# A change to a kernel

A Trainium2 kernel in Tile for eight cores. Each change is traced through the code before it is run; then its result is given, and at the end why.

## The inputs

From the reference program:

~~~python
kernel_name = 'mk_macaron_d2_jaxref_r8_dedac5'
~~~

The reference program's inputs, by name, type and shape, before any split over the cores:

~~~text
L0_attn_x: bfloat16 [16, 512, 128]
L0_attn_Wq: bfloat16 [128, 128]
L0_attn_Wk: bfloat16 [128, 32]
L0_attn_Wv: bfloat16 [128, 32]
L0_attn_Wo: bfloat16 [128, 128]
L0_ffn_Win: bfloat16 [128, 64]
L0_ffn_bin_: bfloat16 [64]
L0_ffn_W1: bfloat16 [64, 16]
L0_ffn_b1: bfloat16 [64, 16]
L0_ffn_W2: bfloat16 [64, 16]
L0_ffn_b2: bfloat16 [64]
L0_ffn_Wout: bfloat16 [64, 128]
L0_ffn_bout: bfloat16 [128]
L1_attn_W_toP: bfloat16 [128, 64]
L1_attn_W_U: bfloat16 [128, 64, 4]
L1_attn_W_F: bfloat16 [128, 64]
L1_attn_W_V: bfloat16 [64, 4]
L1_attn_W_lam: bfloat16 [64, 64]
L1_attn_B_mat: bfloat16 [64, 64]
L1_attn_C_mat: bfloat16 [64, 64]
L1_attn_W_fromP: bfloat16 [64, 128]
L1_ffn_gate_w: bfloat16 [8, 128]
L1_ffn_w1: bfloat16 [8, 128, 512]
L1_ffn_w2: bfloat16 [8, 512, 128]
~~~

## The kernel

This version passes the check below.

~~~python
import numpy as np
import concourse.bass as bass
from concourse import mybir
from concourse.kernels.custom_comms.mesh import tile_mesh_allgather_device
F32 = mybir.dt.float32
F16 = mybir.dt.float16
BF = mybir.dt.bfloat16
AF = mybir.ActivationFunctionType
OP = mybir.AluOpType
AX = mybir.AxisListType
P = 128
NB = 2
NT = 7
NIT = 6
def input_shard_spec():
    return {"L0_attn_x": (("core_a", "core_b", "hbm"), None, None)}
def _consts():
    p = np.arange(P)
    t = np.arange(512, dtype=np.float32)
    inv = 1.0 / 10000.0 ** (np.arange(4, dtype=np.float32) / 4.0)
    fr = t[None, :] * inv[(p % 8) % 4][:, None]
    ident = np.eye(P)
    upper = (p[:, None] < p[None, :]).astype(np.float32)
    ones = np.ones((P, P))
    iota1 = np.tile(np.repeat(np.arange(1, P + 1), 2)[None, :], (P, 1))
    h = np.concatenate([ident, upper, ones, iota1, np.cos(fr), np.sin(fr)], axis=1).astype(np.float16)
    hm = ((p[:, None] % 32) // 8 == np.arange(4)[None, :]).astype(np.float32)
    gm = (p[:, None] // 32 == np.arange(4)[None, :]).astype(np.float32)
    grid = np.concatenate(
        [np.repeat((np.arange(1, NT + 1) / 8.0 * 8.0 ** (-it)), 8) for it in range(NIT)]
    )
    f = np.concatenate([hm, np.full((P, 4), -0.5), gm, np.tile(grid[None, :], (P, 1))], axis=1).astype(np.float32)
    return h, f
def kernel(tc, ins, outs):
    nc = tc.nc
    out = outs[0]
    ch, cf = _consts()
    ch_d = nc.inline_tensor(ch, name="consth")
    cf_d = nc.inline_tensor(cf, name="constf")
    with (
        nc.allow_low_precision("fp16 operands"),
        tc.sbuf_pool(name="w", bufs=1) as wp,
        tc.sbuf_pool(name="wk", bufs=2) as wk,
        tc.psum_pool(name="big", bufs=2) as pbig,
        tc.psum_pool(name="acc", bufs=4) as pacc,
    ):
        X = [wp.tile([P, 4, P], F32, name=f"X{n}") for n in range(NB)]
        xin = [wp.tile([P, 4, P], BF, name=f"xin{n}") for n in range(NB)]
        for n in range(NB):
            nc.sync.dma_start(out=xin[n][:], in_=ins["L0_attn_x"][n].rearrange("(b p) d -> p b d", p=P))
        CH = wp.tile([P, ch.shape[1]], F16, name="CH")
        nc.sync.dma_start(out=CH[:], in_=ch_d[:, :])
        CF = wp.tile([P, cf.shape[1]], F32, name="CF")
        nc.sync.dma_start(out=CF[:], in_=cf_d[:, :])
        ident = CH[:, 0:128]
        upper = CH[:, 128:256]
        ones = CH[:, 256:384]
        iota2 = CH[:, 384:640]
        cosT = CH[:, 640:1152]
        sinT = CH[:, 1152:1664]
        hmask = CF[:, 0:4]
        mhalf = CF[:, 4:8]
        gmask = CF[:, 8:12]
        grid = [CF[:, 12 + 56 * it:12 + 56 * (it + 1)] for it in range(NIT)]
        def load(name, shape, src, eng=None):
            t = wp.tile(shape, BF, name=name)
            (eng or nc.sync).dma_start(out=t[:], in_=src)
            return t
        I = ins
        Win = load("Win", [P, 64], I["L0_ffn_Win"][:, :])
        W1b = load("W1b", [P, 1024], I["L0_ffn_W1"][:, :].flatten().partition_broadcast(P))
        W18 = load("W18", [8, P], I["L0_ffn_W1"][:, :].flatten().rearrange("(c p) -> c p", p=P))
        b18 = load("b18", [8, P], I["L0_ffn_b1"][:, :].flatten().rearrange("(c p) -> c p", p=P))
        W28 = load("W28", [8, P], I["L0_ffn_W2"][:, :].flatten().rearrange("(c p) -> c p", p=P))
        bin8 = load("bin8", [8, 8], I["L0_ffn_bin_"][:].rearrange("(c m) -> c m", m=8))
        b2c = load("b2c", [64, 1], I["L0_ffn_b2"][:].unsqueeze(1))
        Wout = load("Wout", [64, P], I["L0_ffn_Wout"][:, :])
        bout = load("bout", [1, P], I["L0_ffn_bout"][:].unsqueeze(0))
        WoutR = wp.tile([P, 8, P], BF, name="WoutR")
        for m in range(8):
            nc.sync.dma_start(
                out=WoutR[16 * m:16 * m + 16, :, :],
                in_=I["L0_ffn_Wout"][:, :].rearrange("(c m) d -> m c d", m=8)[m:m + 1].broadcast_to([16, 8, P]),
            )
        Wq = load("Wq", [P, 16, 8], I["L0_attn_Wq"][:, :].rearrange("d (h e) -> d h e", e=8))
        Wk = load("Wk", [P, 4, 8], I["L0_attn_Wk"][:, :].rearrange("d (h e) -> d h e", e=8))
        Wv = load("Wv", [P, 32], I["L0_attn_Wv"][:, :])
        Wo = load("Wo", [P, P], I["L0_attn_Wo"][:, :])
        gw = load("gw", [8, P], I["L1_ffn_gate_w"][:, :])
        WtoP = load("WtoP", [P, 64], I["L1_attn_W_toP"][:, :])
        WU = load("WU", [P, 64, 4], I["L1_attn_W_U"][:, :, :])
        WVb = load("WVb", [P, 64, 4], I["L1_attn_W_V"][:, :].flatten().partition_broadcast(P).rearrange("p (a b) -> p a b", b=4))
        Wlam = wp.tile([P, 64], BF, name="Wlam")
        nc.sync.dma_start(out=Wlam[64:128, :], in_=I["L1_attn_W_lam"][:, :])
        Bm = load("Bm", [64, 64], I["L1_attn_B_mat"][:, :])
        Cm = load("Cm", [64, 64], I["L1_attn_C_mat"][:, :])
        Wfp = load("Wfp", [64, P], I["L1_attn_W_fromP"][:, :])
        w1 = wp.tile([P, 8, 512], BF, name="w1")
        w2 = wp.tile([P, 32, P], BF, name="w2")
        for g in range(4):
            nc.sync.dma_start(out=w1[:, 2 * g:2 * g + 2, :], in_=I["L1_ffn_w1"][2 * g:2 * g + 2].rearrange("e d f -> d e f"))
        for g in range(4):
            nc.sync.dma_start(out=w2[:, 8 * g:8 * g + 8, :], in_=I["L1_ffn_w2"][2 * g:2 * g + 2].rearrange("e (t p) d -> p (e t) d", p=P))
        for n in range(NB):
            nc.vector.tensor_copy(out=X[n][:], in_=xin[n][:])
        A = wp.tile([P, 64, 16], F16, name="A")
        nc.vector.tensor_tensor(out=A[:], in0=Win[:].unsqueeze(2).broadcast_to([P, 64, 16]),
                                in1=W1b[:].rearrange("p (m h) -> p m h", h=16), op=OP.mult)
        bias8 = wp.tile([8, 2, P], F32, name="bias8")
        nc.vector.tensor_tensor(out=bias8[:, 0, :].rearrange("p (m h) -> p m h", h=16),
                                in0=bin8[:].unsqueeze(2).broadcast_to([8, 8, 16]),
                                in1=W18[:].rearrange("p (m h) -> p m h", h=16), op=OP.mult)
        nc.vector.tensor_tensor(out=bias8[:, 0, :], in0=bias8[:, 0, :], in1=b18[:], op=OP.add)
        nc.vector.tensor_scalar(out=bias8[:, 1, :], in0=W28[:], scalar1=0.5, scalar2=None, op0=OP.mult)
        i32f = wp.tile([8, 8], F32, name="i32f")
        nc.vector.tensor_copy(out=i32f[:], in_=ident[0:8, 0:8])
        pb = pacc.tile([P, 16], F32, name="pb", tag="acc")
        nc.tensor.transpose(pb[:, 0:8], bias8[:, 0, :], i32f[:])
        nc.tensor.transpose(pb[:, 8:16], bias8[:, 1, :], i32f[:])
        fcol = wp.tile([P, 16], F32, name="fcol")
        nc.vector.tensor_copy(out=fcol[:], in_=pb[:])
        W2o = wp.tile([P, 8, P], F16, name="W2o")
        for c in range(8):
            nc.vector.tensor_scalar(out=W2o[:, c, :], in0=WoutR[:, c, :], scalar1=fcol[:, 8 + c:9 + c], scalar2=None, op0=OP.mult)
        pr = pacc.tile([1, P], F32, name="pr", tag="acc")
        nc.tensor.matmul(pr[:], lhsT=b2c[:], rhs=Wout[:], start=True, stop=True)
        brow = wp.tile([1, 4, P], F16, name="brow")
        brf = wp.tile([1, P], F32, name="brf")
        nc.vector.tensor_tensor(out=brf[:], in0=pr[:], in1=bout[:], op=OP.add)
        nc.vector.tensor_scalar(out=brow[:], in0=brf[:].unsqueeze(1).broadcast_to([1, 4, P]), scalar1=0.5, scalar2=None, op0=OP.mult)
        Wqr = wp.tile([P, 16, 8], BF, name="Wqr")
        nc.gpsimd.tensor_scalar(out=Wqr[:, :, 0:4], in0=Wq[:, :, 4:8], scalar1=-1.0, scalar2=None, op0=OP.mult)
        nc.gpsimd.tensor_copy(out=Wqr[:, :, 4:8], in_=Wq[:, :, 0:4])
        Wkp = wp.tile([P, 4, 4, 8], BF, name="Wkp")
        nc.gpsimd.tensor_copy(out=Wkp[:], in_=Wk[:].unsqueeze(2).broadcast_to([P, 4, 4, 8]))
        Wkr = wp.tile([P, 16, 8], BF, name="Wkr")
        Wkp16 = Wkp[:].rearrange("p a b c -> p (a b) c")
        nc.gpsimd.tensor_scalar(out=Wkr[:, :, 0:4], in0=Wkp16[:, :, 4:8], scalar1=-1.0, scalar2=None, op0=OP.mult)
        nc.gpsimd.tensor_copy(out=Wkr[:, :, 4:8], in_=Wkp16[:, :, 0:4])
        VA = [wp.tile([P, 4, 4, 9], F16, name=f"VA{n}") for n in range(NB)]
        for n in range(NB):
            nc.gpsimd.memset(VA[n][:, :, :, 8:9], 1.0)
        WtF = wp.tile([P, 2, 64], F16, name="WtF")
        tmpU = wp.tile([P, 64, 4], F32, name="tmpU")
        nc.gpsimd.tensor_tensor(out=tmpU[:], in0=WU[:], in1=WVb[:], op=OP.mult)
        sU = wp.tile([P, 64], F32, name="sU")
        nc.vector.tensor_reduce(out=sU[:], in_=tmpU[:], axis=AX.X, op=OP.add)
        nc.gpsimd.tensor_tensor(out=WtF[:, 0, :], in0=sU[:], in1=WtoP[:], op=OP.add)
        WF = load("WF", [P, 64], I["L1_attn_W_F"][:, :])
        nc.gpsimd.tensor_copy(out=WtF[:, 1, :], in_=WF[:])
        pl = pacc.tile([P, 1], F32, name="pl", tag="acc")
        nc.tensor.matmul(pl[64:128, :], lhsT=Wlam[64:128, :], rhs=ones[64:128, 0:1], start=True, stop=True)
        lamb = wp.tile([P, 1], F32, name="lamb")
        nc.vector.tensor_scalar(out=lamb[64:128, :], in0=pl[64:128, :], scalar1=0.25, scalar2=None, op0=OP.mult)
        identb = wp.tile([64, 64], BF, name="identb")
        nc.gpsimd.tensor_copy(out=identb[:], in_=ident[0:64, 0:64])
        pc = pacc.tile([64, 64], BF, name="pc", tag="acc")
        nc.tensor.transpose(pc[:], Cm[:], identb[:])
        CT = wp.tile([64, 64], BF, name="CT")
        nc.vector.tensor_copy(out=CT[:], in_=pc[:])
        pcf = pacc.tile([P, P], F32, name="pcf", tag="acc")
        nc.tensor.matmul(pcf[64:128, :], lhsT=CT[:], rhs=Wfp[:], start=True, stop=True)
        WH = wp.tile([P, P], F16, name="WH")
        nc.vector.tensor_copy(out=WH[64:128, :], in_=pcf[64:128, :])
        nc.gpsimd.tensor_copy(out=WH[0:64, :], in_=Wfp[:])
        pg = pacc.tile([P, 8], F32, name="pg", tag="acc")
        gwh = wp.tile([8, P], F16, name="gwh")
        nc.gpsimd.tensor_copy(out=gwh[:], in_=gw[:])
        pg2 = pacc.tile([P, 8], F16, name="pg2", tag="acc")
        nc.tensor.transpose(pg2[:], gwh[:], ident[0:8, 0:8])
        gT = wp.tile([P, 8], F16, name="gT")
        nc.vector.tensor_copy(out=gT[:], in_=pg2[:])
        def lnorm(n):
            st = wk.tile([P, 4, 6], F32, name="st")
            mv = wk.tile([P, 4, 2], F32, name="mv")
            for b in range(4):
                nc.vector.bn_stats(out=st[:, b, :], in_=X[n][:, b, :])
            for b in range(4):
                nc.vector.bn_aggr(out=mv[:, b, :], in_=st[:, b, :])
            ve = wk.tile([P, 4], F32, name="ve")
            rs = wk.tile([P, 4], F32, name="rs")
            nc.gpsimd.tensor_scalar(out=ve[:], in0=mv[:, :, 1], scalar1=1e-5, scalar2=None, op0=OP.add)
            nc.gpsimd.tensor_tensor(out=rs[:], in0=ve[:], in1=mhalf, op=OP.pow)
            xn = wk.tile([P, 4, P], F16, name="xn")
            for b in range(4):
                nc.vector.tensor_scalar(out=xn[:, b, :], in0=X[n][:, b, :], scalar1=mv[:, b, 0:1],
                                        scalar2=rs[:, b:b + 1], op0=OP.subtract, op1=OP.mult)
            pt = pacc.tile([P, 4, P], F16, name="pt", tag="acc")
            for b in range(4):
                nc.tensor.transpose(pt[:, b, :], xn[:, b, :], ident)
            xnT = wk.tile([P, 512], F16, name="xnT")
            nc.scalar.copy(out=xnT[:], in_=pt[:].rearrange("p b d -> p (b d)"))
            return xn, xnT
        def resid(n, acc):
            nc.vector.tensor_tensor(out=X[n][:], in0=acc[:], in1=X[n][:], op=OP.add)
        def ffn(n):
            xn, xnT = lnorm(n)
            Af = A[:].rearrange("p m h -> p (m h)")
            H = wk.tile([P, 8, 512], F16, name="H")
            for c2 in range(4):
                ph = pbig.tile([P, 2, 512], F32, name="ph", tag="big")
                for j in range(2):
                    c = 2 * c2 + j
                    nc.tensor.matmul(ph[:, j, :], lhsT=Af[:, c * P:(c + 1) * P], rhs=xnT[:], start=True, stop=True)
                    if j == 0:
                        nc.vector.tensor_scalar(out=H[:, c, :], in0=ph[:, j, :], scalar1=fcol[:, c:c + 1], scalar2=0.0,
                                                op0=OP.add, op1=OP.max)
                    else:
                        nc.scalar.activation(out=H[:, c, :], in_=ph[:, j, :], func=AF.Relu, bias=fcol[:, c:c + 1])
            po = pacc.tile([P, 4, P], F32, name="po", tag="acc")
            nc.tensor.matmul(po[:].rearrange("p b d -> p (b d)"), lhsT=ones[0:1, :], rhs=brow[:].rearrange("p b d -> p (b d)"),
                             start=True, stop=False, skip_group_check=True)
            for c in range(8):
                for b in range(4):
                    nc.tensor.matmul(po[:, b, :], lhsT=H[:, c, b * P:(b + 1) * P], rhs=W2o[:, c, :], start=False,
                                     stop=(c == 7 and b == 3), skip_group_check=True)
            resid(n, po)
        def attn(n):
            xn, xnT = lnorm(n)
            QK = []
            for nm, wa, wb in (("q", Wq, Wqr), ("k", Wkp, Wkr)):
                p0 = pbig.tile([P, 2, 512], F32, name="pq", tag="big")
                fl = (lambda t: t[:].rearrange("p a b -> p (a b)")) if nm == "q" else (lambda t: t[:].rearrange("p a b c -> p (a b c)"))
                nc.tensor.matmul(p0[:, 0, :], lhsT=fl(wa), rhs=xnT[:], start=True, stop=True)
                nc.tensor.matmul(p0[:, 1, :], lhsT=wb[:].rearrange("p a b -> p (a b)"), rhs=xnT[:], start=True, stop=True)
                t1 = wk.tile([P, 512], F32, name="t1")
                t2 = wk.tile([P, 512], F32, name="t2")
                nc.vector.tensor_tensor(out=t1[:], in0=p0[:, 0, :], in1=cosT, op=OP.mult)
                nc.vector.tensor_tensor(out=t2[:], in0=p0[:, 1, :], in1=sinT, op=OP.mult)
                r = wk.tile([P, 512], F16, name="r" + nm)
                nc.vector.tensor_tensor(out=r[:], in0=t1[:], in1=t2[:], op=OP.add)
                QK.append(r)
            qT, kT = QK
            KX = wk.tile([P, 4, 512], F16, name="KX")
            for i in range(4):
                nc.vector.tensor_scalar(out=KX[:, i, :], in0=kT[:], scalar1=hmask[:, i:i + 1], scalar2=None, op0=OP.mult)
            QG = wk.tile([P, 4, 512], F16, name="QG")
            for c in range(4):
                nc.vector.tensor_scalar(out=QG[:, c, :], in0=qT[:], scalar1=gmask[:, c:c + 1], scalar2=None, op0=OP.mult)
            pv = pacc.tile([P, 4, 32], F32, name="pv", tag="acc")
            for b in range(4):
                nc.tensor.matmul(pv[:, b, :], lhsT=xnT[:, b * P:(b + 1) * P], rhs=Wv[:], start=True, stop=True)
            nc.vector.tensor_copy(out=VA[n][:, :, :, 0:8], in_=pv[:].rearrange("p b (c e) -> p b c e", e=8))
            Y = [pacc.tile([P, 2, 16, 9], F32, name=f"Y{g}", tag="acc") for g in range(2)]
            started = [False, False]
            tiles = [[(0, 512)], [(1, 384)], [(2, 256), (3, 128)]]
            for i in range(4):
                for cp in range(2):
                    for tl in tiles:
                        ps = pbig.tile([P, 2, 512], F32, name="ps", tag="big")
                        tot = sum(w for _, w in tl)
                        for cc in range(2):
                            c = 2 * cp + cc
                            off = 0
                            for kb, w in tl:
                                nc.tensor.matmul(ps[:, cc, off:off + w], lhsT=KX[:, i, kb * P:(kb + 1) * P],
                                                 rhs=QG[:, c, kb * P:512], start=True, stop=True,
                                                 skip_group_check=True)
                                off += w
                        pe = wk.tile([P, 2, 512], BF, name="pe", bufs=4)
                        nc.scalar.activation(out=pe[:, :, 0:tot], in_=ps[:, :, 0:tot], func=AF.Exp, scale=8 ** -0.5)
                        off = 0
                        for kb, w in tl:
                            nc.gpsimd.affine_select(out=pe[:, :, off:off + P], in_=pe[:, :, off:off + P],
                                                    pattern=[[0, 2], [1, P]], compare_op=OP.is_ge, fill=0.0, base=0,
                                                    channel_multiplier=-1)
                            off += w
                        for cc in range(2):
                            c = 2 * cp + cc
                            h = 4 * c + i
                            off = 0
                            for kb, w in tl:
                                for qb in range(kb, 4):
                                    g, gq = divmod(qb, 2)
                                    nc.tensor.matmul(Y[g][:, gq, h, :], lhsT=pe[:, cc, off + (qb - kb) * P:off + (qb - kb + 1) * P],
                                                     rhs=VA[n][:, kb, c, :], start=not started[g], stop=False, skip_group_check=True)
                                    started[g] = True
                                off += w
            rec = wk.tile([P, 4, 16], F32, name="rec")
            yn = wk.tile([P, 4, 16, 8], F16, name="yn")
            for g in range(2):
                nc.vector.reciprocal(out=rec[:, 2 * g:2 * g + 2, :], in_=Y[g][:, :, :, 8])
                for gq in range(2):
                    b = 2 * g + gq
                    nc.vector.tensor_tensor(out=yn[:, b], in0=Y[g][:, gq, :, 0:8],
                                            in1=rec[:, b, :].unsqueeze(2).broadcast_to([P, 16, 8]), op=OP.mult)
            pt = pacc.tile([P, 4, P], F16, name="pt2", tag="acc")
            for b in range(4):
                nc.tensor.transpose(pt[:, b, :], yn[:, b].rearrange("p h e -> p (h e)"), ident)
            yT = wk.tile([P, 4, P], F16, name="yT")
            nc.vector.tensor_copy(out=yT[:], in_=pt[:])
            po = pacc.tile([P, 4, P], F32, name="po", tag="acc")
            for b in range(4):
                nc.tensor.matmul(po[:, b, :], lhsT=yT[:, b, :], rhs=Wo[:], start=True, stop=True, skip_group_check=True)
            resid(n, po)
        def scan(n):
            xn, xnT = lnorm(n)
            p0 = pacc.tile([P, 512], F32, name="ptf", tag="acc")
            nc.tensor.matmul(p0[:], lhsT=WtF[:].rearrange("p a b -> p (a b)"), rhs=xnT[:], start=True, stop=True)
            TS = wk.tile([P, 512], F16, name="TS")
            th = wk.tile([P, 512], F16, name="th")
            nc.vector.tensor_copy(out=TS[0:64, :], in_=p0[0:64, :])
            nc.scalar.activation(out=th[64:128, :], in_=p0[64:128, :], func=AF.Tanh, scale=0.5)
            pu = pbig.tile([P, 2, 512], F32, name="pu", tag="big")
            nc.tensor.matmul(pu[64:128, 0, :], lhsT=Wlam[64:128, :], rhs=th[64:128, :], start=True, stop=True)
            nc.tensor.matmul(pu[64:128, 1, :], lhsT=Bm[:], rhs=TS[0:64, :], start=True, stop=True)
            lam = wk.tile([P, 512], F32, name="lam")
            nc.scalar.activation(out=lam[64:128, :], in_=pu[64:128, 0, :], func=AF.Tanh, scale=0.25, bias=lamb[64:128, :])
            nc.vector.tensor_scalar(out=lam[64:128, :], in0=lam[64:128, :], scalar1=0.5, scalar2=0.5, op0=OP.mult, op1=OP.add)
            nc.vector.tensor_tensor_scan(out=TS[64:128, :], data0=lam[64:128, :], data1=pu[64:128, 1, :], initial=0.0,
                                         op0=OP.mult, op1=OP.add)
            po = pacc.tile([P, 4, P], F32, name="po", tag="acc")
            for b in range(4):
                nc.tensor.matmul(po[:, b, :], lhsT=TS[:, b * P:(b + 1) * P], rhs=WH[:], start=True, stop=True, skip_group_check=True)
            resid(n, po)
        def moe(n):
            xn, xnT = lnorm(n)
            pg = pacc.tile([P, 4, 8], F32, name="pgs", tag="acc")
            for b in range(4):
                nc.tensor.matmul(pg[:, b, :], lhsT=xnT[:, b * P:(b + 1) * P], rhs=gT[:], start=True, stop=True, skip_group_check=True)
            mx = wk.tile([P, 4], F32, name="mx")
            nc.vector.tensor_reduce(out=mx[:], in_=pg[:], axis=AX.X, op=OP.max)
            es = wk.tile([P, 4, 8], F32, name="es")
            nc.vector.tensor_tensor(out=es[:], in0=pg[:], in1=mx[:].unsqueeze(2).broadcast_to([P, 4, 8]), op=OP.subtract)
            nc.scalar.activation(out=es[:], in_=es[:], func=AF.Exp)
            sm = wk.tile([P, 4], F32, name="sm")
            nc.vector.tensor_reduce(out=sm[:], in_=es[:], axis=AX.X, op=OP.add)
            nc.vector.reciprocal(out=sm[:], in_=sm[:])
            pp = wk.tile([P, 4, 8], F32, name="pp")
            nc.vector.tensor_tensor(out=pp[:], in0=es[:], in1=sm[:].unsqueeze(2).broadcast_to([P, 4, 8]), op=OP.mult)
            p16 = wk.tile([P, 4, 8], F16, name="p16")
            nc.gpsimd.tensor_scalar(out=p16[:], in0=pp[:], scalar1=0.5, scalar2=None, op0=OP.mult)
            lo = wk.tile([P, 8], F32, name="lo")
            nc.vector.memset(lo[:], 0.0)
            for it in range(NIT):
                g3 = grid[it].rearrange("p (t e) -> p t e", e=8)
                if it == 0:
                    thr = g3
                else:
                    th_t = wk.tile([P, NT, 8], F32, name="thr")
                    nc.vector.tensor_tensor(out=th_t[:], in0=lo[:].unsqueeze(1).broadcast_to([P, NT, 8]), in1=g3, op=OP.add)
                    thr = th_t[:]
                cmp = wk.tile([P, 4, NT, 8], F16, name="cmp")
                for b in range(0, 1):
                    nc.vector.tensor_tensor(out=cmp[:], in0=pp[:].unsqueeze(2).broadcast_to([P, 4, NT, 8]),
                                            in1=thr.unsqueeze(1).broadcast_to([P, 4, NT, 8]), op=OP.is_ge)
                pcn = pacc.tile([P, NT, 8], F32, name="pcn", tag="acc")
                for b in range(4):
                    nc.tensor.matmul(pcn[:].rearrange("p t e -> p (t e)"), lhsT=ones, rhs=cmp[:, b].rearrange("p t e -> p (t e)"),
                                     start=(b == 0), stop=(b == 3))
                ge = wk.tile([P, NT, 8], F32, name="ge")
                nc.vector.tensor_scalar(out=ge[:], in0=pcn[:], scalar1=127.5, scalar2=8.0 ** (-it) / 8.0, op0=OP.is_ge, op1=OP.mult)
                dl = wk.tile([P, 8], F32, name="dl")
                nc.vector.tensor_reduce(out=dl[:], in_=ge[:].rearrange("p t e -> p e t"), axis=AX.X, op=OP.add)
                lo2 = wk.tile([P, 8], F32, name="lo")
                nc.vector.tensor_tensor(out=lo2[:], in0=lo[:], in1=dl[:], op=OP.add)
                lo = lo2
            m = wk.tile([P, 4, 8], F16, name="m")
            nc.vector.tensor_tensor(out=m[:], in0=pp[:], in1=lo[:].unsqueeze(1).broadcast_to([P, 4, 8]), op=OP.is_ge)
            mf = m[:].rearrange("p b e -> p (b e)")
            pcs = pacc.tile([P, 32], F32, name="pcs", tag="acc")
            nc.tensor.matmul(pcs[:], lhsT=upper, rhs=mf, start=True, stop=False, skip_group_check=True)
            for s in range(1, 4):
                nc.tensor.matmul(pcs[:, 8 * s:32], lhsT=ones, rhs=mf[:, 0:32 - 8 * s], start=False, stop=(s == 3), skip_group_check=True)
            slot = wk.tile([P, 32], F16, name="slot")
            nc.vector.scalar_tensor_tensor(out=slot[:], in0=pcs[:], scalar=1.0, in1=mf, op0=OP.add, op1=OP.mult)
            S = wk.tile([P, 4, 4, P, 2], F16, name="S", bufs=1)
            for b in range(4):
                nc.vector.tensor_tensor(out=S[:, b].rearrange("p q j k -> p q j k"),
                                        in0=iota2.rearrange("p (j k) -> p j k", k=2).unsqueeze(1).broadcast_to([P, 4, P, 2]),
                                        in1=slot[:, 8 * b:8 * b + 8].rearrange("p (q k) -> p q k", k=2).unsqueeze(2).broadcast_to([P, 4, P, 2]),
                                        op=OP.is_equal)
            px = pbig.tile([P, 2, 512], F32, name="px", tag="big")
            for b in range(4):
                for hf in range(2):
                    nc.tensor.matmul(px[:, hf, :], lhsT=xn[:, b, :], rhs=S[:, b, 2 * hf:2 * hf + 2].rearrange("p q j k -> p (q j k)"),
                                     start=(b == 0), stop=(b == 3))
            xs = wk.tile([P, 8, P], F16, name="xs")
            nc.vector.tensor_copy(out=xs[:, 0:4, :].rearrange("p (q k) j -> p q k j", k=2), in_=px[:, 0, :].rearrange("p (q j k) -> p q k j", k=2, j=P))
            nc.scalar.copy(out=xs[:, 4:8, :].rearrange("p (q k) j -> p q k j", k=2), in_=px[:, 1, :].rearrange("p (q j k) -> p q k j", k=2, j=P))
            pgs = pacc.tile([P, 8], F32, name="pgv", tag="acc")
            first = True
            for e in range(8):
                for b in range(4):
                    nc.tensor.matmul(pgs[:, e:e + 1], lhsT=S[:, b, e // 2, :, e % 2], rhs=p16[:, b, e:e + 1], start=first,
                                     stop=(b == 3), skip_group_check=True)
                    first = False
            gv = wk.tile([P, 8], F32, name="gv")
            nc.vector.tensor_copy(out=gv[:], in_=pgs[:])
            ST = wk.tile([P, 8, 512], F16, name="ST", bufs=1)
            for e in range(8):
                pst = pacc.tile([P, 512], F16, name="pst", tag="acc")
                for b in range(4):
                    nc.tensor.transpose(pst[:, b * P:(b + 1) * P], S[:, b, e // 2, :, e % 2], ident)
                if e % 2 == 0:
                    nc.vector.tensor_copy(out=ST[:, e, :], in_=pst[:])
                else:
                    nc.scalar.copy(out=ST[:, e, :], in_=pst[:])
            y = wk.tile([P, 8, P], F16, name="y")
            for e2 in range(4):
                ph = pbig.tile([P, 2, 512], F32, name="ph", tag="big")
                for j in range(2):
                    e = 2 * e2 + j
                    for ft in range(4):
                        nc.tensor.matmul(ph[:, j, ft * P:(ft + 1) * P], lhsT=w1[:, e, ft * P:(ft + 1) * P], rhs=xs[:, e, :],
                                         start=True, stop=True, skip_group_check=True)
                hT = wk.tile([P, 2, 512], F16, name="hT")
                nc.scalar.activation(out=hT[:], in_=ph[:], func=AF.Gelu)
                py = pacc.tile([P, 2, P], F32, name="py", tag="acc")
                for j in range(2):
                    e = 2 * e2 + j
                    for ft in range(4):
                        nc.tensor.matmul(py[:, j, :], lhsT=hT[:, j, ft * P:(ft + 1) * P], rhs=w2[:, 4 * e + ft, :],
                                         start=(ft == 0), stop=(ft == 3), skip_group_check=True)
                nc.vector.tensor_tensor(out=y[:, 2 * e2:2 * e2 + 2, :], in0=py[:],
                                        in1=gv[:, 2 * e2:2 * e2 + 2].unsqueeze(2).broadcast_to([P, 2, P]), op=OP.mult)
            po = pacc.tile([P, 4, P], F32, name="po", tag="acc")
            for b in range(4):
                for e in range(8):
                    nc.tensor.matmul(po[:, b, :], lhsT=ST[:, e, b * P:(b + 1) * P], rhs=y[:, e, :], start=(e == 0), stop=(e == 7),
                                     skip_group_check=True)
            return po
        def fin(n):
            po = moe(n)
            mine = wp.tile([P, 512], BF, name=f"mine{n}")
            nc.vector.tensor_tensor(out=mine[:].rearrange("p (b d) -> p b d", d=P), in0=po[:], in1=X[n][:], op=OP.add)
            every = wp.tile([P, 8, 512], BF, name=f"every{n}")
            tile_mesh_allgather_device(tc, every[:], mine[:], "R p f -> S p R f", replica_groups=[list(range(8))])
            ov = out[:, :, :].rearrange("(r n) (b p) d -> n p r b d", n=2, p=P)
            for r in range(8):
                nc.sync.dma_start(out=ov[n][:, r], in_=every[:, r, :].rearrange("p (b d) -> p b d", d=P))
        ffn(0)
        ffn(1)
        attn(0)
        ffn(0)
        resid(0, moe(0))
        attn(1)
        ffn(1)
        scan(0)
        fin(0)
        resid(1, moe(1))
        scan(1)
        fin(1)
~~~

## The check

Each version is built for the chip and then run in the instruction-level simulator with its race detector on. The run must end, and the outputs must be finite and agree with the reference within bounds. A version can fail by a data race, a semaphore race, a deadlock, NaN or inf, wrong values, a read of memory that it has not written, or a refusal by the build. The simulator fills memory that was never written with NaN and refuses most reads of bytes that still belong to an earlier tile. Tile gives a tile its slot at its first write; tiles of one tag take their slots in the order in which the code first writes them, while other ready work may be reordered; a deadlock over slots is found when the kernel is built.

## Change 1, to the kernel above

~~~diff
--- before.py
+++ after.py
@@ -40,10 +40,15 @@
     with (
         nc.allow_low_precision("fp16 operands"),
         tc.sbuf_pool(name="w", bufs=1) as wp,
-        tc.sbuf_pool(name="wk", bufs=2) as wk,
+        tc.sbuf_pool(name="wk0", bufs=1) as wk0,
+        tc.sbuf_pool(name="wk1", bufs=1) as wk1,
         tc.psum_pool(name="big", bufs=2) as pbig,
-        tc.psum_pool(name="acc", bufs=4) as pacc,
+        tc.psum_pool(name="acc0", bufs=2) as pacc0,
+        tc.psum_pool(name="acc1", bufs=2) as pacc1,
     ):
+        wks = [wk0, wk1]
+        paccs = [pacc0, pacc1]
+        pacc = pacc0
         X = [wp.tile([P, 4, P], F32, name=f"X{n}") for n in range(NB)]
         xin = [wp.tile([P, 4, P], BF, name=f"xin{n}") for n in range(NB)]
         for n in range(NB):
@@ -171,6 +176,7 @@
         gT = wp.tile([P, 8], F16, name="gT")
         nc.vector.tensor_copy(out=gT[:], in_=pg2[:])
         def lnorm(n):
+            wk, pacc = wks[n], paccs[n]
             st = wk.tile([P, 4, 6], F32, name="st")
             mv = wk.tile([P, 4, 2], F32, name="mv")
             for b in range(4):
@@ -194,19 +200,20 @@
         def resid(n, acc):
             nc.vector.tensor_tensor(out=X[n][:], in0=acc[:], in1=X[n][:], op=OP.add)
         def ffn(n):
+            wk, pacc = wks[n], paccs[n]
             xn, xnT = lnorm(n)
             Af = A[:].rearrange("p m h -> p (m h)")
-            H = wk.tile([P, 8, 512], F16, name="H")
+            H = wk.tile([P, 8, 512], F16, name="H", tag="Hh")
             for c2 in range(4):
-                ph = pbig.tile([P, 2, 512], F32, name="ph", tag="big")
                 for j in range(2):
+                    ph = pacc.tile([P, 512], F32, name="ph", tag="acc")
                     c = 2 * c2 + j
-                    nc.tensor.matmul(ph[:, j, :], lhsT=Af[:, c * P:(c + 1) * P], rhs=xnT[:], start=True, stop=True)
+                    nc.tensor.matmul(ph[:], lhsT=Af[:, c * P:(c + 1) * P], rhs=xnT[:], start=True, stop=True)
                     if j == 0:
-                        nc.vector.tensor_scalar(out=H[:, c, :], in0=ph[:, j, :], scalar1=fcol[:, c:c + 1], scalar2=0.0,
+                        nc.vector.tensor_scalar(out=H[:, c, :], in0=ph[:], scalar1=fcol[:, c:c + 1], scalar2=0.0,
                                                 op0=OP.add, op1=OP.max)
                     else:
-                        nc.scalar.activation(out=H[:, c, :], in_=ph[:, j, :], func=AF.Relu, bias=fcol[:, c:c + 1])
+                        nc.scalar.activation(out=H[:, c, :], in_=ph[:], func=AF.Relu, bias=fcol[:, c:c + 1])
             po = pacc.tile([P, 4, P], F32, name="po", tag="acc")
             nc.tensor.matmul(po[:].rearrange("p b d -> p (b d)"), lhsT=ones[0:1, :], rhs=brow[:].rearrange("p b d -> p (b d)"),
                              start=True, stop=False, skip_group_check=True)
@@ -216,36 +223,40 @@
                                      stop=(c == 7 and b == 3), skip_group_check=True)
             resid(n, po)
         def attn(n):
+            wk, pacc = wks[n], paccs[n]
             xn, xnT = lnorm(n)
             QK = []
             for nm, wa, wb in (("q", Wq, Wqr), ("k", Wkp, Wkr)):
-                p0 = pbig.tile([P, 2, 512], F32, name="pq", tag="big")
+                p0 = pacc.tile([P, 512], F32, name="pq", tag="acc")
+                p1 = pacc.tile([P, 512], F32, name="pq2", tag="acc")
                 fl = (lambda t: t[:].rearrange("p a b -> p (a b)")) if nm == "q" else (lambda t: t[:].rearrange("p a b c -> p (a b c)"))
-                nc.tensor.matmul(p0[:, 0, :], lhsT=fl(wa), rhs=xnT[:], start=True, stop=True)
-                nc.tensor.matmul(p0[:, 1, :], lhsT=wb[:].rearrange("p a b -> p (a b)"), rhs=xnT[:], start=True, stop=True)
+                nc.tensor.matmul(p0[:], lhsT=fl(wa), rhs=xnT[:], start=True, stop=True)
+                nc.tensor.matmul(p1[:], lhsT=wb[:].rearrange("p a b -> p (a b)"), rhs=xnT[:], start=True, stop=True)
                 t1 = wk.tile([P, 512], F32, name="t1")
                 t2 = wk.tile([P, 512], F32, name="t2")
-                nc.vector.tensor_tensor(out=t1[:], in0=p0[:, 0, :], in1=cosT, op=OP.mult)
-                nc.vector.tensor_tensor(out=t2[:], in0=p0[:, 1, :], in1=sinT, op=OP.mult)
+                nc.vector.tensor_tensor(out=t1[:], in0=p0[:], in1=cosT, op=OP.mult)
+                nc.vector.tensor_tensor(out=t2[:], in0=p1[:], in1=sinT, op=OP.mult)
                 r = wk.tile([P, 512], F16, name="r" + nm)
                 nc.vector.tensor_tensor(out=r[:], in0=t1[:], in1=t2[:], op=OP.add)
                 QK.append(r)
             qT, kT = QK
-            KX = wk.tile([P, 4, 512], F16, name="KX")
+            KX = wk.tile([P, 4, 512], F16, name="KX", bufs=1)
             for i in range(4):
                 nc.vector.tensor_scalar(out=KX[:, i, :], in0=kT[:], scalar1=hmask[:, i:i + 1], scalar2=None, op0=OP.mult)
-            QG = wk.tile([P, 4, 512], F16, name="QG")
+            QG = wk.tile([P, 4, 512], F16, name="QG", bufs=1)
             for c in range(4):
                 nc.vector.tensor_scalar(out=QG[:, c, :], in0=qT[:], scalar1=gmask[:, c:c + 1], scalar2=None, op0=OP.mult)
             pv = pacc.tile([P, 4, 32], F32, name="pv", tag="acc")
             for b in range(4):
                 nc.tensor.matmul(pv[:, b, :], lhsT=xnT[:, b * P:(b + 1) * P], rhs=Wv[:], start=True, stop=True)
             nc.vector.tensor_copy(out=VA[n][:, :, :, 0:8], in_=pv[:].rearrange("p b (c e) -> p b c e", e=8))
-            Y = [pacc.tile([P, 2, 16, 9], F32, name=f"Y{g}", tag="acc") for g in range(2)]
-            started = [False, False]
+            rec = wk.tile([P, 4, 16], F32, name="rec")
+            yn = wk.tile([P, 4, 4, 4, 8], F16, name="yn")
             tiles = [[(0, 512)], [(1, 384)], [(2, 256), (3, 128)]]
-            for i in range(4):
-                for cp in range(2):
+            for cp in range(2):
+                Y = pacc.tile([P, 4, 2, 4, 9], F32, name="Y", tag="acc")
+                started = False
+                for i in range(4):
                     for tl in tiles:
                         ps = pbig.tile([P, 2, 512], F32, name="ps", tag="big")
                         tot = sum(w for _, w in tl)
@@ -267,26 +278,20 @@
                             off += w
                         for cc in range(2):
                             c = 2 * cp + cc
-                            h = 4 * c + i
                             off = 0
                             for kb, w in tl:
                                 for qb in range(kb, 4):
-                                    g, gq = divmod(qb, 2)
-                                    nc.tensor.matmul(Y[g][:, gq, h, :], lhsT=pe[:, cc, off + (qb - kb) * P:off + (qb - kb + 1) * P],
-                                                     rhs=VA[n][:, kb, c, :], start=not started[g], stop=False, skip_group_check=True)
-                                    started[g] = True
+                                    nc.tensor.matmul(Y[:, qb, cc, i, :], lhsT=pe[:, cc, off + (qb - kb) * P:off + (qb - kb + 1) * P],
+                                                     rhs=VA[n][:, kb, c, :], start=not started, stop=False, skip_group_check=True)
+                                    started = True
                                 off += w
-            rec = wk.tile([P, 4, 16], F32, name="rec")
-            yn = wk.tile([P, 4, 16, 8], F16, name="yn")
-            for g in range(2):
-                nc.vector.reciprocal(out=rec[:, 2 * g:2 * g + 2, :], in_=Y[g][:, :, :, 8])
-                for gq in range(2):
-                    b = 2 * g + gq
-                    nc.vector.tensor_tensor(out=yn[:, b], in0=Y[g][:, gq, :, 0:8],
-                                            in1=rec[:, b, :].unsqueeze(2).broadcast_to([P, 16, 8]), op=OP.mult)
+                nc.vector.reciprocal(out=rec[:, :, 8 * cp:8 * cp + 8].rearrange("p b (c i) -> p b c i", i=4), in_=Y[:, :, :, :, 8])
+                for b in range(4):
+                    nc.vector.tensor_tensor(out=yn[:, b, 2 * cp:2 * cp + 2], in0=Y[:, b, :, :, 0:8],
+                                            in1=rec[:, b, 8 * cp:8 * cp + 8].rearrange("p (c i) -> p c i", i=4).unsqueeze(3).broadcast_to([P, 2, 4, 8]), op=OP.mult)
             pt = pacc.tile([P, 4, P], F16, name="pt2", tag="acc")
             for b in range(4):
-                nc.tensor.transpose(pt[:, b, :], yn[:, b].rearrange("p h e -> p (h e)"), ident)
+                nc.tensor.transpose(pt[:, b, :], yn[:, b].rearrange("p c i e -> p (c i e)"), ident)
             yT = wk.tile([P, 4, P], F16, name="yT")
             nc.vector.tensor_copy(out=yT[:], in_=pt[:])
             po = pacc.tile([P, 4, P], F32, name="po", tag="acc")
@@ -294,6 +299,7 @@
                 nc.tensor.matmul(po[:, b, :], lhsT=yT[:, b, :], rhs=Wo[:], start=True, stop=True, skip_group_check=True)
             resid(n, po)
         def scan(n):
+            wk, pacc = wks[n], paccs[n]
             xn, xnT = lnorm(n)
             p0 = pacc.tile([P, 512], F32, name="ptf", tag="acc")
             nc.tensor.matmul(p0[:], lhsT=WtF[:].rearrange("p a b -> p (a b)"), rhs=xnT[:], start=True, stop=True)
@@ -301,19 +307,21 @@
             th = wk.tile([P, 512], F16, name="th")
             nc.vector.tensor_copy(out=TS[0:64, :], in_=p0[0:64, :])
             nc.scalar.activation(out=th[64:128, :], in_=p0[64:128, :], func=AF.Tanh, scale=0.5)
-            pu = pbig.tile([P, 2, 512], F32, name="pu", tag="big")
-            nc.tensor.matmul(pu[64:128, 0, :], lhsT=Wlam[64:128, :], rhs=th[64:128, :], start=True, stop=True)
-            nc.tensor.matmul(pu[64:128, 1, :], lhsT=Bm[:], rhs=TS[0:64, :], start=True, stop=True)
+            pl = pacc.tile([P, 512], F32, name="pl", tag="acc")
+            pu = pacc.tile([P, 512], F32, name="pu", tag="acc")
+            nc.tensor.matmul(pl[64:128, :], lhsT=Wlam[64:128, :], rhs=th[64:128, :], start=True, stop=True)
+            nc.tensor.matmul(pu[64:128, :], lhsT=Bm[:], rhs=TS[0:64, :], start=True, stop=True)
             lam = wk.tile([P, 512], F32, name="lam")
-            nc.scalar.activation(out=lam[64:128, :], in_=pu[64:128, 0, :], func=AF.Tanh, scale=0.25, bias=lamb[64:128, :])
+            nc.scalar.activation(out=lam[64:128, :], in_=pl[64:128, :], func=AF.Tanh, scale=0.25, bias=lamb[64:128, :])
             nc.vector.tensor_scalar(out=lam[64:128, :], in0=lam[64:128, :], scalar1=0.5, scalar2=0.5, op0=OP.mult, op1=OP.add)
-            nc.vector.tensor_tensor_scan(out=TS[64:128, :], data0=lam[64:128, :], data1=pu[64:128, 1, :], initial=0.0,
+            nc.vector.tensor_tensor_scan(out=TS[64:128, :], data0=lam[64:128, :], data1=pu[64:128, :], initial=0.0,
                                          op0=OP.mult, op1=OP.add)
             po = pacc.tile([P, 4, P], F32, name="po", tag="acc")
             for b in range(4):
                 nc.tensor.matmul(po[:, b, :], lhsT=TS[:, b * P:(b + 1) * P], rhs=WH[:], start=True, stop=True, skip_group_check=True)
             resid(n, po)
         def moe(n):
+            wk, pacc = wks[n], paccs[n]
             xn, xnT = lnorm(n)
             pg = pacc.tile([P, 4, 8], F32, name="pgs", tag="acc")
             for b in range(4):
@@ -330,7 +338,7 @@
             nc.vector.tensor_tensor(out=pp[:], in0=es[:], in1=sm[:].unsqueeze(2).broadcast_to([P, 4, 8]), op=OP.mult)
             p16 = wk.tile([P, 4, 8], F16, name="p16")
             nc.gpsimd.tensor_scalar(out=p16[:], in0=pp[:], scalar1=0.5, scalar2=None, op0=OP.mult)
-            lo = wk.tile([P, 8], F32, name="lo")
+            lo = wk.tile([P, 8], F32, name="lo", bufs=2)
             nc.vector.memset(lo[:], 0.0)
             for it in range(NIT):
                 g3 = grid[it].rearrange("p (t e) -> p t e", e=8)
@@ -352,7 +360,7 @@
                 nc.vector.tensor_scalar(out=ge[:], in0=pcn[:], scalar1=127.5, scalar2=8.0 ** (-it) / 8.0, op0=OP.is_ge, op1=OP.mult)
                 dl = wk.tile([P, 8], F32, name="dl")
                 nc.vector.tensor_reduce(out=dl[:], in_=ge[:].rearrange("p t e -> p e t"), axis=AX.X, op=OP.add)
-                lo2 = wk.tile([P, 8], F32, name="lo")
+                lo2 = wk.tile([P, 8], F32, name="lo", bufs=2)
                 nc.vector.tensor_tensor(out=lo2[:], in0=lo[:], in1=dl[:], op=OP.add)
                 lo = lo2
             m = wk.tile([P, 4, 8], F16, name="m")
@@ -370,14 +378,18 @@
                                         in0=iota2.rearrange("p (j k) -> p j k", k=2).unsqueeze(1).broadcast_to([P, 4, P, 2]),
                                         in1=slot[:, 8 * b:8 * b + 8].rearrange("p (q k) -> p q k", k=2).unsqueeze(2).broadcast_to([P, 4, P, 2]),
                                         op=OP.is_equal)
-            px = pbig.tile([P, 2, 512], F32, name="px", tag="big")
-            for b in range(4):
-                for hf in range(2):
-                    nc.tensor.matmul(px[:, hf, :], lhsT=xn[:, b, :], rhs=S[:, b, 2 * hf:2 * hf + 2].rearrange("p q j k -> p (q j k)"),
+            xs = wk.tile([P, 8, P], F16, name="xs")
+            for hf in range(2):
+                px = pacc.tile([P, 512], F32, name="px", tag="acc")
+                for b in range(4):
+                    nc.tensor.matmul(px[:], lhsT=xn[:, b, :], rhs=S[:, b, 2 * hf:2 * hf + 2].rearrange("p q j k -> p (q j k)"),
                                      start=(b == 0), stop=(b == 3))
-            xs = wk.tile([P, 8, P], F16, name="xs")
-            nc.vector.tensor_copy(out=xs[:, 0:4, :].rearrange("p (q k) j -> p q k j", k=2), in_=px[:, 0, :].rearrange("p (q j k) -> p q k j", k=2, j=P))
-            nc.scalar.copy(out=xs[:, 4:8, :].rearrange("p (q k) j -> p q k j", k=2), in_=px[:, 1, :].rearrange("p (q j k) -> p q k j", k=2, j=P))
+                xo = xs[:, 4 * hf:4 * hf + 4, :].rearrange("p (q k) j -> p q k j", k=2)
+                xi = px[:].rearrange("p (q j k) -> p q k j", k=2, j=P)
+                if hf == 0:
+                    nc.vector.tensor_copy(out=xo, in_=xi)
+                else:
+                    nc.scalar.copy(out=xo, in_=xi)
             pgs = pacc.tile([P, 8], F32, name="pgv", tag="acc")
             first = True
             for e in range(8):
@@ -388,32 +400,29 @@
             gv = wk.tile([P, 8], F32, name="gv")
             nc.vector.tensor_copy(out=gv[:], in_=pgs[:])
             ST = wk.tile([P, 8, 512], F16, name="ST", bufs=1)
+            for e2 in range(4):
+                pst = pacc.tile([P, 2, 512], F16, name="pst", tag="acc")
+                for j in range(2):
+                    for b in range(4):
+                        nc.tensor.transpose(pst[:, j, b * P:(b + 1) * P], S[:, b, e2, :, j], ident)
+                nc.vector.tensor_copy(out=ST[:, 2 * e2:2 * e2 + 2, :], in_=pst[:])
+            y = wk.tile([P, 8, P], F16, name="y")
+            hT = wk.tile([P, 8, 512], F16, name="hT", tag="Hh")
             for e in range(8):
-                pst = pacc.tile([P, 512], F16, name="pst", tag="acc")
-                for b in range(4):
-                    nc.tensor.transpose(pst[:, b * P:(b + 1) * P], S[:, b, e // 2, :, e % 2], ident)
-                if e % 2 == 0:
-                    nc.vector.tensor_copy(out=ST[:, e, :], in_=pst[:])
-                else:
-                    nc.scalar.copy(out=ST[:, e, :], in_=pst[:])
-            y = wk.tile([P, 8, P], F16, name="y")
-            for e2 in range(4):
-                ph = pbig.tile([P, 2, 512], F32, name="ph", tag="big")
-                for j in range(2):
-                    e = 2 * e2 + j
+                ph = pacc.tile([P, 512], F32, name="ph", tag="acc")
+                for ft in range(4):
+                    nc.tensor.matmul(ph[:, ft * P:(ft + 1) * P], lhsT=w1[:, e, ft * P:(ft + 1) * P], rhs=xs[:, e, :],
+                                     start=True, stop=True, skip_group_check=True)
+                nc.scalar.activation(out=hT[:, e, :], in_=ph[:], func=AF.Gelu)
+            for e4 in range(2):
+                py = pacc.tile([P, 4, P], F32, name="py", tag="acc")
+                for j in range(4):
+                    e = 4 * e4 + j
                     for ft in range(4):
-                        nc.tensor.matmul(ph[:, j, ft * P:(ft + 1) * P], lhsT=w1[:, e, ft * P:(ft + 1) * P], rhs=xs[:, e, :],
-                                         start=True, stop=True, skip_group_check=True)
-                hT = wk.tile([P, 2, 512], F16, name="hT")
-                nc.scalar.activation(out=hT[:], in_=ph[:], func=AF.Gelu)
-                py = pacc.tile([P, 2, P], F32, name="py", tag="acc")
-                for j in range(2):
-                    e = 2 * e2 + j
-                    for ft in range(4):
-                        nc.tensor.matmul(py[:, j, :], lhsT=hT[:, j, ft * P:(ft + 1) * P], rhs=w2[:, 4 * e + ft, :],
+                        nc.tensor.matmul(py[:, j, :], lhsT=hT[:, e, ft * P:(ft + 1) * P], rhs=w2[:, 4 * e + ft, :],
                                          start=(ft == 0), stop=(ft == 3), skip_group_check=True)
-                nc.vector.tensor_tensor(out=y[:, 2 * e2:2 * e2 + 2, :], in0=py[:],
-                                        in1=gv[:, 2 * e2:2 * e2 + 2].unsqueeze(2).broadcast_to([P, 2, P]), op=OP.mult)
+                nc.vector.tensor_tensor(out=y[:, 4 * e4:4 * e4 + 4, :], in0=py[:],
+                                        in1=gv[:, 4 * e4:4 * e4 + 4].unsqueeze(2).broadcast_to([P, 4, P]), op=OP.mult)
             po = pacc.tile([P, 4, P], F32, name="po", tag="acc")
             for b in range(4):
                 for e in range(8):
~~~

### Trace

1. Hunks in order.
 - Pools: `wk` (bufs 2) becomes `wk0` and `wk1` (bufs 1 each). `acc` (bufs 4) becomes `acc0` and `acc1` (bufs 2 each). Setup uses `pacc = pacc0`.
 - `lnorm`, `ffn`, `attn`, `scan` and `moe` pick `wks[n], paccs[n]`.
 - `ffn`: `H` gets tag `Hh`; `ph` becomes a one-bank tile per chunk in tag `acc`.
 - `attn`: `pq` is split into two one-bank tiles; `KX` and `QG` have bufs 1; `Y` is now per `cp`, [P,4,2,4,9]; `yn` is [P,4,4,4,8]; `rec` is filled in halves.
 - `scan`: `pu` is split into `pl` and `pu`.
 - `moe`: `lo` gets bufs 2; `px` is one tile per `hf`; `pst` holds two experts; `hT` is one [P,8,512] tile in tag `Hh`; `py` holds four experts.

2. PSUM space. `big` is [P,2,512] F32, 4096 B, so 2 bufs take 4 banks. `acc0` and `acc1` take 2 banks each. The total is 8, exactly what the Trainium skill gives per partition. Each `acc` tile must fit 2048 B: `Y` is 288 floats, 1152 B; `py` is 512 floats, 2048 B; `pst` is 1024 halves, 2048 B; `ph`, `px`, `pl` and `pu` are 2048 B. All fit one bank.

3. SBUF space. The `w` pool is about 64,500 B per partition, the largest parts being `every` 16,384 B, `w1` 8192 B and `w2` 8192 B. One working pool holds `Hh` 8192, `pe` 4×2048, `S` 8192, `ST` 8192, `KX` and `QG` 8192, `t1` and `t2` 4096, `rq` and `rk` 2048, `xn` and `xnT` 2048, `yn`, `yT` and `rec` 2304, `TS`, `th` and `lam` 4096, `xs` and `y` 4096, and small tiles under 2000. That is about 61,600 B, or 123,200 B for two. The sum is near 187,700 B, against about 208 KiB usable (212,992 B). The margin is above 20 KiB. The allgather's own needs are not printed.

4. Names. Is a bare `wk` still read outside the functions? Setup allocates only from `wp` and `pacc`, and each function assigns both names on its first line. `resid` and `fin` use neither. Nothing is undefined.

5. With one buffer, can two live tiles share a tag? `qT` and `kT` are both live, and both come from the variable `r`, with `name="r" + nm`. If the variable name made the tag, `rk` would wait for `rq` forever. `load` allocates each of its weights as `t = wp.tile(shape, BF, name=name)` in a pool with bufs 1, and those weights live together in the version that passes. So the given name makes the tag, and `rq` and `rk` are distinct.

6. `lo` in the search. Trip 0: `lo` takes slot 0; `lo2` takes slot 1 and reads slot 0. Trip 1: `thr` reads slot 1; the next `lo2` takes slot 0, whose last reader was trip 0's add. Trip 5 ends with `lo` in slot 0 while slot 1 is free after the add. Two slots suffice. `thr`, `cmp`, `ge` and `dl` are each finished with by the time the next trip needs them; none waits on its own successor.

7. Setup with 2 slots in `acc0`. First writes run `pb, pr, pl, pc, pcf, pg2`; `pg` is never written and takes no slot. `pb` is read by `fcol`, `pr` by `brf`, `pl` by `lamb`, `pc` by `CT`, `pcf` by `WH`, `pg2` by `gT`. `pcf` needs `CT`, whose source `pc` is earlier. No reader needs a later `acc` tile, so the chain drains.

8. `ffn` slots. `pt` takes A and is released by `xnT`. Then `ph` tiles alternate; each is released by its one relu. `po` is first written after the eighth `ph`. `H` waits only for the earlier `Hh` tile, whose readers are matmuls of an earlier stage on the same `n`.

9. `attn` slots. `pt` A, q `p0` B, `p1` A after the `xnT` copy, k `p0` B after `t1`, k `p1` A after `t2`, `pv` B, `Y` for cp 0 in A, `Y` for cp 1 in B after the copy into `VA`, `pt2` in A after cp 0's `yn` multiplies, `po` in B. For k, `t1` waits for the q add, which needs only q data. Does a `ps` tile wait on something later? Each `ps` is freed by its `Exp`, whose `pe` needs one of 4 slots freed by `Y` matmuls of earlier tiles. cp 0's last `pe` needs only cp 0's `Y`. No cycle appears.

10. Accumulation in `Y`. At i=0, tile (0,512), cc=0, qb=0, `start=not started` is true and clears the bits of the whole bank on all 128 partitions, as the Trainium skill states. Every other region [qb, cc, i] then meets clear bits on its kb=0 matmul, which overwrites; kb=1, 2, 3 add. For qb=3 the four kb values come from the tiles (0), (1), (2,3). The old loop had i outside cp; now cp is outside, and each `Y` sees all four i for its two c. `started` resets per cp. The 32 regions of 9 columns are all written before `reciprocal` reads column 8.

11. Head order. Before, h = 4c+i with width 8. Now `yn[:, b, 2*cp+cc, i, e]` flattened as `(c i e)` gives offset 8(4c+i)+e, the same. `rec` column 8cp+4cc+i equals 4c+i. The multiply has shapes [P,2,4,8] on out, `Y[:, b, :, :, 0:8]` and the broadcast: three free dims, as `cmp` already has. The reciprocal's operands are [P,4,2,4] on both sides. Only one input of the multiply is in PSUM.

12. `scan`. `ptf` sits in B after `pt` in A; `pl` takes A once `xnT` is copied; `pu` takes B once both readers of `ptf`, the `TS` copy and `th`, are done, and both are needed for these matmuls anyway. `po` takes A after `lam`'s Tanh reads `pl`. The scan reads `lam` in SBUF and `pu` in PSUM, partitions 64 to 127, all written.

13. `moe`, front. `px`: for each hf, four b matmuls with start at b=0, in its own bank. `xo` for hf=0 is rows 0:4 and for hf=1 rows 4:8, matching the removed copies. `pst`: expert 2·e2+j reads `S[:, b, e2, :, j]`, equal to e//2 and e%2; the copy lands in `ST[:, 2*e2:2*e2+2]`. A 1024-half contiguous transpose output writes aligned pairs.

14. `moe`, back. Eight `ph` tiles each drain into `hT[:, e, :]`. Then `py` for e4=0 uses j=0..3. Each j's `start` at ft=0 clears bits of the whole bank but not data; groups are issued to completion one after another, so j=0's finished sums stay. `y[:, 4*e4:4*e4+4]` is multiplied by `gv` at the same experts. e4=1 covers 4 to 7. `po` follows in code order.

15. Could hT overwrite an `H` still being read? The shared tag makes `hT` wait for release by the `po` matmuls of `ffn`, and `X[n]` orders the stages as well. The removed double buffering took no hand-written wait with it; Tile forms all of them.

16. Weighing. No certain fault turned up in slots, space, shapes or accumulation. The riskiest new access is the per-cp `Y` in a two-slot tag, closed by `start=not started` with `started = False` per cp, and by `pv` being freed before cp 1. The remaining doubt is the allgather's unseen space and builder rules on the 3-free-dim patterns. The version is expected to pass.

Verdict before the run: it passes the check (chance of passing: 88 in 100).

### Result

The version passed the check.

## Why change 1 passed

A near version deadlocked:

~~~text
concourse.bass_interp.DeadlockException: Deadlock detected!
Tile lo_987 (needed by I-988, InstTensorTensor from kernel.py::364) is waiting for a slot of tag 'lo' (without tag= or offset=, a tile's tag is its name) of pool 'wk0' (bufs=1); all of that tag's slots are held by lo_974.
Tile lo_2265 (needed by I-2266, InstTensorTensor from kernel.py::364) is waiting for a slot of tag 'lo' (without tag= or offset=, a tile's tag is its name) of pool 'wk1' (bufs=1); all of that tag's slots are held by lo_2252.
If the tiles on a line above must be live at the same time, raise bufs= for their tag or give some of them another tag.
[cut]
~~~

From that version to this one:

~~~diff
--- before.py
+++ after.py
@@ -204,5 +204,5 @@
             xn, xnT = lnorm(n)
             Af = A[:].rearrange("p m h -> p (m h)")
-            H = wk.tile([P, 8, 512], F16, name="H")
+            H = wk.tile([P, 8, 512], F16, name="H", tag="Hh")
             for c2 in range(4):
                 for j in range(2):
@@ -241,8 +241,8 @@
                 QK.append(r)
             qT, kT = QK
-            KX = wk.tile([P, 4, 512], F16, name="KX")
+            KX = wk.tile([P, 4, 512], F16, name="KX", bufs=1)
             for i in range(4):
                 nc.vector.tensor_scalar(out=KX[:, i, :], in0=kT[:], scalar1=hmask[:, i:i + 1], scalar2=None, op0=OP.mult)
-            QG = wk.tile([P, 4, 512], F16, name="QG")
+            QG = wk.tile([P, 4, 512], F16, name="QG", bufs=1)
             for c in range(4):
                 nc.vector.tensor_scalar(out=QG[:, c, :], in0=qT[:], scalar1=gmask[:, c:c + 1], scalar2=None, op0=OP.mult)
@@ -339,5 +339,5 @@
             p16 = wk.tile([P, 4, 8], F16, name="p16")
             nc.gpsimd.tensor_scalar(out=p16[:], in0=pp[:], scalar1=0.5, scalar2=None, op0=OP.mult)
-            lo = wk.tile([P, 8], F32, name="lo")
+            lo = wk.tile([P, 8], F32, name="lo", bufs=2)
             nc.vector.memset(lo[:], 0.0)
             for it in range(NIT):
@@ -361,5 +361,5 @@
                 dl = wk.tile([P, 8], F32, name="dl")
                 nc.vector.tensor_reduce(out=dl[:], in_=ge[:].rearrange("p t e -> p e t"), axis=AX.X, op=OP.add)
-                lo2 = wk.tile([P, 8], F32, name="lo")
+                lo2 = wk.tile([P, 8], F32, name="lo", bufs=2)
                 nc.vector.tensor_tensor(out=lo2[:], in0=lo[:], in1=dl[:], op=OP.add)
                 lo = lo2
@@ -408,5 +408,5 @@
                 nc.vector.tensor_copy(out=ST[:, 2 * e2:2 * e2 + 2, :], in_=pst[:])
             y = wk.tile([P, 8, P], F16, name="y")
-            hT = wk.tile([P, 8, 512], F16, name="hT")
+            hT = wk.tile([P, 8, 512], F16, name="hT", tag="Hh")
             for e in range(8):
                 ph = pacc.tile([P, 512], F32, name="ph", tag="acc")
~~~

The easiest place to break was the threshold search in `moe`. Both working pools drop to `bufs=1`, yet `nc.vector.tensor_tensor(out=lo2[:], in0=lo[:], in1=dl[:], op=OP.add)` reads one `lo` tile while writing another of the same tag. In the passing version `lo = wk.tile([P, 8], F32, name="lo", bufs=2)` and the matching `lo2` line give that tag two slots. From the second trip on, the new tile takes the slot whose last reader was the previous trip's add.

The near version lacks `bufs=2` on those two lines. Its message says `lo_987`, needed by an `InstTensorTensor`, waits for tag 'lo' of pool 'wk0' (bufs=1), whose only slot is held by `lo_974`; 'wk1' shows the same with `lo_2265` and `lo_2252`. The hunk that starts at line 361 puts the add on line 364, the line that the message names: the add needs a slot that is freed only once it has itself read the old tile. The rule, that a tag's tiles share its slots and that without `tag=` or `offset=` the name is the tag, comes from the message.

The other lines that differ do not appear in the part of the message that is shown. `bufs=1` on `KX` and `QG` repeats the pool's value. The shared tag `Hh` on `H` and `hT` joins tiles of successive stages: the `H` readers end with the matmuls into `po`, before `moe` writes `hT`.

On a chip. No chip run of this version is shown, and a pass in the simulator leaves that open.

The trace in hindsight. The forecast was right. Step 6 decided it: two `lo` slots, alternating, end after six trips in slot 0. Step 5's reading that the name is the tag, for tiles without `tag=` or `offset=`, is confirmed by the message. Its "forever" is too strong: the only readers of `rq` are the multiplies into `QG`, which do not need `rk`, so with a shared tag they could still run first and free the slot.

Step 3's figure for the `w` pool, about 64,500 B, holds on a recount: constants 3328+1392, `X` and `xin` 6144, `w1` and `w2` 16384, `mine` and `every` 18432, `WoutR`, `A` and `W2o` 6144, `W1b` 2048, `WU`, `WVb` and `tmpU` 2048, together 55920; the remaining small weights, `VA`, `brow`, `bias8` and the rest add about 8500. The pass settles the space. Step 3 left the allgather's space open, as its lines are not printed; that doubt is settled too.

To carry over. When a pool's `bufs` drops to 1, look for each loop-carried tile whose successor of the same tag is computed from it, and check that its tag keeps two slots.
